# Feed-forward stage: moving the expert accumulation to GpSimd and one high-part copy in four to VectorE

A Trainium2 kernel in raw Bass, reviewed for correctness before it was run.

## The reference

~~~python
import numpy as np
import jax
import jax.numpy as jnp
def _softmax(x, axis=-1):
    return jax.nn.softmax(x, axis=axis)
def _gelu(x):
    return jax.nn.gelu(x, approximate=True)
def _silu(x):
    return jax.nn.silu(x)
def _sigmoid(x):
    return jax.nn.sigmoid(x)
def _layernorm(x, axis=-1, eps=1e-05):
    m = jnp.mean(x, axis=axis, keepdims=True)
    v = jnp.var(x, axis=axis, keepdims=True)
    return (x - m) / jnp.sqrt(v + eps)
def _scatter_add(tgt, idx, src, axis=0):
    return tgt.at[idx].add(src)
def _segment_sum(src, seg, n):
    return jax.ops.segment_sum(src, seg, n)
kernel_name = 'mk_seq_postln_d1_jaxref_r8_340118'
def setup_inputs(seed: int=0):
    np.random.seed(seed)
    _w = jnp.asarray
    def _L0_attn_setup():
        import jax, jax.numpy as jnp
        import numpy as np
        import math
        N_EMBD = 128
        N_HEAD = 16
        HEAD = N_EMBD // N_HEAD
        LAMBDA_INIT = 0.8 - 0.6 * math.exp(-0.3 * (4 - 1))
        EPS = 1e-05
        key = jax.random.key(seed)
        ks = jax.random.split(key, 12)
        s = 1.0 / math.sqrt(N_EMBD)
        inp = {'x': jax.random.normal(ks[0], (2, 256, N_EMBD), dtype=jnp.float32), 'q1_w': jax.random.normal(ks[1], (N_EMBD, N_EMBD), dtype=jnp.float32) * s, 'q2_w': jax.random.normal(ks[2], (N_EMBD, N_EMBD), dtype=jnp.float32) * s, 'k1_w': jax.random.normal(ks[3], (N_EMBD, N_EMBD), dtype=jnp.float32) * s, 'k2_w': jax.random.normal(ks[4], (N_EMBD, N_EMBD), dtype=jnp.float32) * s, 'v_w': jax.random.normal(ks[5], (N_EMBD, 2 * N_EMBD), dtype=jnp.float32) * s, 'c_w': jax.random.normal(ks[6], (2 * N_EMBD, N_EMBD), dtype=jnp.float32) * (1.0 / math.sqrt(2 * N_EMBD)), 'lambda_q1': jax.random.normal(ks[7], (N_HEAD, HEAD), dtype=jnp.float32) * 0.1, 'lambda_k1': jax.random.normal(ks[8], (N_HEAD, HEAD), dtype=jnp.float32) * 0.1, 'lambda_q2': jax.random.normal(ks[9], (N_HEAD, HEAD), dtype=jnp.float32) * 0.1, 'lambda_k2': jax.random.normal(ks[10], (N_HEAD, HEAD), dtype=jnp.float32) * 0.1}
        return inp
    _L0_attn_in = _L0_attn_setup()
    def _L0_ffn_setup():
        import jax, jax.numpy as jnp
        import numpy as np
        B, S, DIM = (4, 256, 128)
        E, K, HID = (8, 2, 512)
        key = jax.random.key(seed)
        ks = jax.random.split(key, 8)
        init = lambda k, sh: jax.random.normal(k, sh, jnp.float32) * 0.02
        return {'x': jax.random.normal(ks[0], (B, S, DIM), jnp.float32), 'gate_w': init(ks[1], (DIM, E)), 'gate_b': jnp.zeros((E,), jnp.float32), 'w1': init(ks[2], (E, DIM, HID)), 'b1': jnp.zeros((E, HID), jnp.float32), 'w2': init(ks[3], (E, HID, DIM)), 'b2': jnp.zeros((E, DIM), jnp.float32), 'ws1': init(ks[4], (DIM, HID)), 'bs1': jnp.zeros((HID,), jnp.float32), 'ws2': init(ks[5], (HID, DIM)), 'bs2': jnp.zeros((DIM,), jnp.float32)}
    _L0_ffn_in = _L0_ffn_setup()
    _d = {'L0_attn_x': _L0_attn_in['x'], 'L0_attn_q1_w': _L0_attn_in['q1_w'], 'L0_attn_q2_w': _L0_attn_in['q2_w'], 'L0_attn_k1_w': _L0_attn_in['k1_w'], 'L0_attn_k2_w': _L0_attn_in['k2_w'], 'L0_attn_v_w': _L0_attn_in['v_w'], 'L0_attn_c_w': _L0_attn_in['c_w'], 'L0_attn_lambda_q1': _L0_attn_in['lambda_q1'], 'L0_attn_lambda_k1': _L0_attn_in['lambda_k1'], 'L0_attn_lambda_q2': _L0_attn_in['lambda_q2'], 'L0_attn_lambda_k2': _L0_attn_in['lambda_k2'], 'L0_ffn_gate_w': _L0_ffn_in['gate_w'], 'L0_ffn_gate_b': _L0_ffn_in['gate_b'], 'L0_ffn_w1': _L0_ffn_in['w1'], 'L0_ffn_b1': _L0_ffn_in['b1'], 'L0_ffn_w2': _L0_ffn_in['w2'], 'L0_ffn_b2': _L0_ffn_in['b2'], 'L0_ffn_ws1': _L0_ffn_in['ws1'], 'L0_ffn_bs1': _L0_ffn_in['bs1'], 'L0_ffn_ws2': _L0_ffn_in['ws2'], 'L0_ffn_bs2': _L0_ffn_in['bs2']}
    _x0 = _d['L0_attn_x']
    _d['L0_attn_x'] = jax.random.normal(jax.random.fold_in(jax.random.key(seed), 1), (32, 256, 128), dtype=_x0.dtype)
    del _x0
    return _d
def reference(L0_attn_x, L0_attn_q1_w, L0_attn_q2_w, L0_attn_k1_w, L0_attn_k2_w, L0_attn_v_w, L0_attn_c_w, L0_attn_lambda_q1, L0_attn_lambda_k1, L0_attn_lambda_q2, L0_attn_lambda_k2, L0_ffn_gate_w, L0_ffn_gate_b, L0_ffn_w1, L0_ffn_b1, L0_ffn_w2, L0_ffn_b2, L0_ffn_ws1, L0_ffn_bs1, L0_ffn_ws2, L0_ffn_bs2):
    def _L0_attn_ref(x, q1_w, q2_w, k1_w, k2_w, v_w, c_w, lambda_q1, lambda_k1, lambda_q2, lambda_k2):
        import jax, jax.numpy as jnp
        import numpy as np
        import math
        N_EMBD = 128
        N_HEAD = 16
        HEAD = N_EMBD // N_HEAD
        LAMBDA_INIT = 0.8 - 0.6 * math.exp(-0.3 * (4 - 1))
        EPS = 1e-05
        B, T, C = x.shape
        H, hs = (N_HEAD, HEAD)
        def heads(w, d):
            return (x @ w).reshape(B, T, H, d).transpose(0, 2, 1, 3)
        q1 = heads(q1_w, hs)
        q2 = heads(q2_w, hs)
        k1 = heads(k1_w, hs)
        k2 = heads(k2_w, hs)
        v = heads(v_w, 2 * hs)
        scale = 1.0 / math.sqrt(hs)
        causal = jnp.tril(jnp.ones((T, T), dtype=bool))
        neg = jnp.float32(-jnp.inf)
        att1 = jnp.einsum('bhqd,bhkd->bhqk', q1, k1) * scale
        att2 = jnp.einsum('bhqd,bhkd->bhqk', q2, k2) * scale
        att1 = jax.nn.softmax(jnp.where(causal, att1, neg), axis=-1)
        att2 = jax.nn.softmax(jnp.where(causal, att2, neg), axis=-1)
        lam1 = jnp.exp(jnp.sum(lambda_q1 * lambda_k1, axis=-1))
        lam2 = jnp.exp(jnp.sum(lambda_q2 * lambda_k2, axis=-1))
        lam = (lam1 - lam2 + LAMBDA_INIT)[None, :, None, None]
        att = att1 - lam * att2
        y = jnp.einsum('bhqk,bhkd->bhqd', att, v)
        mu = jnp.mean(y, axis=-1, keepdims=True)
        var = jnp.mean(jnp.square(y - mu), axis=-1, keepdims=True)
        y = (y - mu) / jnp.sqrt(var + EPS)
        y = y * (1.0 - LAMBDA_INIT)
        y = y.transpose(0, 2, 1, 3).reshape(B, T, 2 * C)
        return y @ c_w
    def _L0_ffn_ref(x, gate_w, gate_b, w1, b1, w2, b2, ws1, bs1, ws2, bs2):
        import jax, jax.numpy as jnp
        import numpy as np
        B, S, DIM = (4, 256, 128)
        E, K, HID = (8, 2, 512)
        orig_shape = x.shape
        xf = x.reshape(-1, DIM)
        logits = xf @ gate_w + gate_b
        top_w, top_i = jax.lax.top_k(logits, K)
        gw = jax.nn.softmax(top_w, axis=-1).astype(xf.dtype)
        combine = (gw[:, :, None] * jax.nn.one_hot(top_i, E, dtype=xf.dtype)).sum(axis=1)
        out = jnp.zeros_like(xf)
        for e in range(E):
            h = jax.nn.gelu(xf @ w1[e] + b1[e], approximate=False)
            out = out + combine[:, e:e + 1] * (h @ w2[e] + b2[e])
        shared = jax.nn.gelu(xf @ ws1 + bs1, approximate=False) @ ws2 + bs2
        return (out + shared).reshape(orig_shape)
    x = L0_attn_x
    x = _layernorm(x + _L0_attn_ref(x, L0_attn_q1_w, L0_attn_q2_w, L0_attn_k1_w, L0_attn_k2_w, L0_attn_v_w, L0_attn_c_w, L0_attn_lambda_q1, L0_attn_lambda_k1, L0_attn_lambda_q2, L0_attn_lambda_k2), axis=-1)
    x = _layernorm(x + _L0_ffn_ref(x, L0_ffn_gate_w, L0_ffn_gate_b, L0_ffn_w1, L0_ffn_b1, L0_ffn_w2, L0_ffn_b2, L0_ffn_ws1, L0_ffn_bs1, L0_ffn_ws2, L0_ffn_bs2), axis=-1)
    return x
_drawn_inputs = setup_inputs
def setup_inputs(seed=0):
    import zlib
    import numpy as np
    out = dict(_drawn_inputs(seed))
    spreads = {'L0_ffn_gate_b': (0.0, 0.1),
     'L0_ffn_b1': (0.0, 0.488),
     'L0_ffn_b2': (0.0, 0.1),
     'L0_ffn_bs1': (0.0, 0.373),
     'L0_ffn_bs2': (0.0, 0.1)}
    factors = {'L0_attn_lambda_q1': 3.913,
     'L0_attn_lambda_k1': 4.859,
     'L0_attn_lambda_q2': 4.544,
     'L0_attn_lambda_k2': 3.679}
    for name, (base, spread) in spreads.items():
        noise = np.random.default_rng([zlib.crc32(name.encode()), seed]).standard_normal(out[name].shape)
        drawn = base * np.exp(spread * noise) if base else spread * noise
        out[name] = jnp.asarray(drawn.astype(out[name].dtype))
    for name, factor in factors.items():
        out[name] = (out[name] * factor).astype(out[name].dtype)
    return out
~~~

## The kernel before

This version passed the check below.

Parts that the change does not touch are left out, as marked.

~~~python
import math
from contextlib import ExitStack
import concourse.bass as bass
import concourse.mybir as mybir
B, T, C = 32, 256, 128
H, HS = 16, 8
DV = 2 * HS
P = 128
NQT = T // P
QUADS = H // 4
OCT = QUADS // 2
UNITS = 4
ITEMS = 3 * UNITS
HALF = ITEMS // 2
E, HID = 8, 512
HC = HID // P
GT = 512
NG = B * T // GT
TT = GT // P
LAMBDA_INIT = 0.8 - 0.6 * math.exp(-0.3 * (4 - 1))
KEEP = 1.0 - LAMBDA_INIT
EPS = 1e-5
SCALE = 1.0 / math.sqrt(HS)
NEG = -1e30
# ... lines 25 to 27 left out
ALU = mybir.AluOpType
ACT = mybir.ActivationFunctionType
AX = mybir.AxisListType
def build(nc, x, q1_w, q2_w, k1_w, k2_w, v_w, c_w, lambda_q1, lambda_k1, lambda_q2, lambda_k2,
          gate_w, gate_b, w1, b1, w2, b2, ws1, bs1, ws2, bs2, out):
    ctx = ExitStack()
    with ctx:
        def sb(name, shape, dt=F32):
            return ctx.enter_context(nc.sbuf_tensor(name, shape, dt))
        def sem(name):
            return ctx.enter_context(nc.semaphore(name))
        x1_dram = nc.dram_tensor("x1_dram", [B, P, NQT, C], F32, kind="Internal").ap()
        t = dict(x=x, q1_w=q1_w, q2_w=q2_w, k1_w=k1_w, k2_w=k2_w, v_w=v_w, c_w=c_w,
                 lambdas=(lambda_q1, lambda_k1, lambda_q2, lambda_k2), x1=x1_dram, out=out)
        banks = [ctx.enter_context(nc.psum_tensor(f"bank{i}", [P, 512], F32)) for i in range(8)]
        ident = sb("ident", [P, P])
        with ExitStack() as own:
            attention(nc, lambda n, s, d=F32: own.enter_context(nc.sbuf_tensor(n, s, d)), sem, banks, ident, t)
# ... lines 46 to 48 left out
def attention(nc, sb, sem, banks, ident, t):
# ... lines 50 to 153 left out
    LAM_SUM = 4
    def wait_apart(eng, s, value):
        eng.wait_ge(s, value)
        eng.sem_inc(waits_passed, 1)
    def wait(eng, s, value):
        if not isinstance(value, int) or value > 0:
            eng.wait_ge(s, value)
    def loop(eng, iteration):
        iteration(0, True, False)
        with eng.Fori(1, B - 1) as n:
# ... lines 164 to 167 left out
    with blk as block:
# ... lines 169 to 218 left out
        @block.gpsimd
        def _(pool):
            nc.gpsimd.memset(ident[:], 0.0).then_inc(setup_pool, 1)
            nc.gpsimd.memset(causal[:], 0.0).then_inc(setup_pool, 1)
            nc.gpsimd.memset(neg_half[:], -0.5).then_inc(setup_pool, 1)
            pool.wait_ge(setup_pool, 3)
            nc.gpsimd.affine_select(out=ident[:], in_=ident[:], compare_op=ALU.not_equal, fill=1.0,
                                    base=0, pattern=[[-1, P]], channel_multiplier=1).then_inc(setup_pool, 1)
            nc.gpsimd.affine_select(out=causal[:], in_=causal[:], compare_op=ALU.is_ge, fill=NEG,
                                    base=0, pattern=[[-1, P]], channel_multiplier=1).then_inc(setup_pool, 1)
            for d in (*q_diag, *k_diag):
                nc.gpsimd.memset(d[:].bitcast(F32), 0.0).then_inc(diag_zeroed, 1)
            pool.wait_ge(setup_pool, 5)
            nc.gpsimd.tensor_copy(ident_bf[:], ident[:]).then_inc(consts_ready, 1)
            def mask(o, g, items):
                for j in items:
                    wait_apart(pool, exp_done, ITEMS * o + j + 1)
                    if j % 3 == 2:
                        v = probs[g][:, j, :].rearrange("p (a q) -> p a q", q=P)
# ... lines 238 to 243 left out
            def centre_heads(n):
                wait_apart(pool, sum_done, n)
                nc.gpsimd.tensor_scalar(y_mean[:], y_sum[:], 1.0 / DV, None, ALU.mult).then_inc(pool_step, 1)
                pool.wait_ge(pool_step, 4 * (n - 1) + 1)
                nc.gpsimd.tensor_sub(y_cent[:], y_diff[:], bc(y_mean)).then_inc(pool_step, 1)
                pool.wait_ge(pool_step, 4 * (n - 1) + 2)
                nc.gpsimd.tensor_mul(y_sq[:], y_cent[:], y_cent[:]).then_inc(sq_done, 1)
            def scale_heads(n):
                wait_apart(pool, var_done, n)
                nc.gpsimd.tensor_scalar(y_rstd[:], y_var[:], 1.0 / (DV * KEEP * KEEP), EPS / (KEEP * KEEP),
                                        ALU.mult, ALU.add).then_inc(pool_step, 1)
                pool.wait_ge(pool_step, 4 * (n - 1) + 3)
                nc.gpsimd.tensor_tensor(y_mean[:], y_rstd[:], neg_half[:], ALU.pow).then_inc(pool_step, 1)
                pool.wait_ge(pool_step, 4 * (n - 1) + 4)
                nc.gpsimd.tensor_mul(y_out[:].rearrange("p t (h d) -> p (t h) d", d=DV), y_cent[:],
                                     bc(y_mean)).then_inc(heads_done, 1)
            def residual_rstd(n):
                wait_apart(pool, mv_done, n)
                nc.gpsimd.tensor_scalar(z_veps[:], z_mv[:, :, 1], EPS, None, ALU.add).then_inc(veps_done, 1)
                pool.wait_ge(veps_done, n)
                nc.gpsimd.tensor_tensor(z_rstd[:], z_veps[:], neg_half[:, 0:NQT], ALU.pow).then_inc(rstd_done, 1)
            def iteration(n, start, end):
                for g in range(OCT):
# ... lines 267 to 282 left out
        def _(act):
# ... lines 284 to 286 left out
            def round_proj(o, j):
                act.wait_ge(proj_ready, 4 * o + j + 1)
                if j < 2:
                    nc.scalar.activation(rounded[:, j, :], proj_bank[j][:], ACT.Identity, scale=pat[:, 3:4],
                                         bias=pat[:, 4:5]).then_inc(round_done, 1)
                else:
                    nc.scalar.activation(rounded[:, j, :], proj_bank[j % 2][:], ACT.Copy,
                                         scale=pat[:, 1:2]).then_inc(round_done, 1)
            def save_y(o, q):
                act.wait_ge(y_ready, 2 * o + q + 1)
# ... lines 297 to 300 left out
            def exponentials(o, g, items):
                for j in items:
                    act.wait_ge(exp_ready, ITEMS * o + j + 1)
                    nc.scalar.activation(probs[g][:, j, :], exp_bank[j % 2][:], ACT.Exp,
                                         scale=SCALE).then_inc(exp_done, 1)
            def iteration(n, start, end):
                for g in range(OCT):
                    o = OCT * n + g
                    cur, old = start, (end if g == 0 else start)
                    more = start and (g == 0 or not isinstance(n, int) or n < B - 1)
                    if old:
                        exponentials(o - 1, 1 - g, range(HALF, ITEMS))
# ... lines 313 to 325 left out
                    if cur:
                        exponentials(o, g, range(HALF))
            loop(act, iteration)
        @block.vector
        def _(dve):
# ... lines 331 to 371 left out
            def stack(o, g, j):
                q = j % 2
                src, keep = proj_bank[q], (pat[:, 2:3] if j < 2 else pat[:, 0:1])
                dst = (k_stack if j < 2 else q_stack)[g]
                dve.wait_ge(round_done, 4 * o + j + 1)
                nc.vector.scalar_tensor_tensor(
                    out=dst[:, q].rearrange("p m t -> p (m t)"), in0=src[:], scalar=keep,
                    in1=rounded[:, j, :], op0=ALU.mult, op1=ALU.add).then_inc(stack_done, 1)
            def save_v(n):
                dve.wait_ge(v_ready, n + 1)
# ... lines 382 to 412 left out
            def maximum(o, g, j):
                row = 32 * (j // 3) + 3 * HS
                dve.wait_ge(max_ready, ITEMS * o + j + 1)
                src = max_bank[j % 3][:]
                if j % 3 == 2:
                    dst = maxima[:, 0, :, :, row]
                    src = src.rearrange("p (a m k) -> p a m k", a=2, k=P)
                else:
                    dst = maxima[:, 1, j % 3, :, row]
                    src = src.rearrange("p (m k) -> p m k", k=T)
                nc.vector.reduce_max(dst, src, AX.X).then_inc(max_done, 1)
            def residual(n):
                dve.wait_ge(cw_ready, n)
# ... lines 426 to 449 left out
            def iteration(n, start, end):
                for g in range(OCT):
                    o = OCT * n + g
                    cur, old = start, (end if g == 0 else start)
                    more = start and (g == 0 or not isinstance(n, int) or n < B - 1)
                    for j in range(ITEMS):
                        if cur:
                            maximum(o, g, j)
                        if j == 3 and g == 0 and end and not (isinstance(n, int) and n < 2):
                            normalize(n - 1)
                        if j == 3 and g == 1 and end:
# ... lines 461 to 480 left out
            iteration(1, True, True)
            with dve.Fori(2, B - 1) as n:
                iteration(n, True, True)
            iteration(B - 1, True, True)
# ... lines 485 to 487 left out
        def _(pe):
# ... lines 489 to 494 left out
            def transpose_x(n):
                pe.wait_ge(x_in_loaded, 16 * (n + 1))
                wait(pe, v_saved, n)
                for i in range(NQT):
                    last = nc.tensor.transpose(x_bank[:, i * P:(i + 1) * P], x_in[:, i, :], ident[:])
# ... lines 500 to 504 left out
            def project(o, g, j):
                quad = 2 * g + j % 2
                bank, m0 = proj_bank[j % 2], (2 if j < 2 else 0)
                wait(pe, stack_done, 4 * o + j - 1)
                for m in range(2):
                    hi, lo = (w[:, m0 + m, quad].rearrange("p a c -> p (a c)") for w in (w_hi, w_lo))
# ... lines 511 to 519 left out
            def max_scores(o, g, j):
# ... lines 521 to 524 left out
                if kind == 0:
                    pe.wait_ge(k_diag_in[u], 16 * (o + 1))
                wait(pe, max_done, ITEMS * o + j - 2)
                parts = [(kind, m, 1, T) for m in range(2)] if kind < 2 else \
                        [(a, m, 0, P) for a in range(2) for m in range(2)]
                at = 0
# ... lines 531 to 535 left out
                if kind < 2:
                    dst = bank[:].rearrange("p (m k) -> p m k", k=T)[:, :, P:T]
                else:
                    dst = bank[:].rearrange("p (m k) -> p m k", k=P)
                mask = causal[:].unsqueeze(1).broadcast_to([P, dst.shape[1], P])
                mm(dst, ident_bf[:], mask, start=False, stop=True, skip_group_check=True).then_inc(max_ready, 1)
            def exp_scores(o, g, j):
                u, kind = j // 3, j % 3
                bank = exp_bank[j % 2]
                if kind == 0:
                    pe.wait_ge(q_diag_in[u], 16 * (o + 1))
                wait(pe, exp_done, ITEMS * o + j - 1)
                parts = [(kind, m, 0, 0, T) for m in range(2)] if kind < 2 else \
                        [(a, m, 1, P, P) for a in range(2) for m in range(2)]
                at = 0
# ... lines 551 to 556 left out
            def shift(o, q):
                if q == 0:
                    pe.wait_ge(max_done, ITEMS * (o + 1))
                    wait(pe, y_scaled, 2 * (o - 1))
                for m in range(2):
                    for i in range(NQT):
# ... lines 563 to 565 left out
            def attend(o, g, q, m):
                if q == 0 and m == 0:
                    pe.wait_ge(masked, ITEMS * (o + 1))
                    wait(pe, y_saved, 2 * o)
                quad = 2 * g + q
                for kt in range(NQT):
                    for u in range(UNITS):
                        if kt == 0:
                            rhs, q0, w = probs[g][:, 3 * u + q, m * T:(m + 1) * T], 0, T
                        else:
                            c = (2 * q + m) * P
                            rhs, q0, w = probs[g][:, 3 * u + 2, c:c + P], P, P
# ... lines 578 to 581 left out
            def transpose_y(o, q):
                wait(pe, y_scaled, 2 * o)
                pe.wait_ge(y_saved, 2 * o + q + 1)
                for m in range(2):
# ... lines 586 to 608 left out
            def iteration(n, start, end):
                for g in range(OCT):
                    o = OCT * n + g
                    cur, old = start, (end if g == 0 else start)
                    more = start and (g == 0 or not isinstance(n, int) or n < B - 1)
                    for j in range(ITEMS):
                        if cur:
# ... lines 616 to 649 left out
                    for j in range(HALF):
# ... lines 651 to 666 left out
                        if cur:
                            exp_scores(o, g, j)
            loop(pe, iteration)
def feed_forward(nc, sb, sem, banks, ident, t):
    NE = E + 1
    CH = NE * HC
    PG = GT // T
    PAIRS = NG // 2
    SLOTS = 3
    RAW = 4
    gate_w = sb("gate_w", [P, E])
    gate_b = sb("gate_b", [P, E])
    w_raw = [sb(f"ffn_w_raw{i}", [P, HID]) for i in range(RAW)]
    w1_hi = sb("w1_hi", [P, NE, HID], F32R)
    w1_lo = sb("w1_lo", [P, NE, HID], F32R)
    w2_hi = sb("w2_hi", [P, NE, HC * C], F32R)
    w2_lo = sb("w2_lo", [P, NE, HC * C], F32R)
    bias_rows = sb("bias_rows", [CH + NE, P])
    bias = sb("bias", [P, CH + NE])
    xg = [sb(f"xg{i}", [P, TT, C]) for i in range(2)]
    xt = sb("xt", [P, GT])
    x_hi = [sb(f"x_hi{i}", [P, GT], F32R) for i in range(2)]
    x_lo = [sb(f"x_lo{i}", [P, GT], F32R) for i in range(2)]
    logits = sb("logits", [P, TT, E])
    rest = sb("rest", [P, TT, E])
    hit = sb("hit", [P, TT, E])
    first = sb("first", [P, TT, E])
    second = sb("second", [P, TT, E])
    comb = sb("comb", [P, TT, E])
    rev = sb("rev", [P, E])
    top1 = sb("top1", [P, TT])
    top2 = sb("top2", [P, TT])
    rank = sb("rank", [P, TT])
    gap = sb("gap", [P, TT])
    wt1 = sb("wt1", [P, TT])
    wt2 = sb("wt2", [P, TT])
    comb_rows = sb("comb_rows", [TT * E, P])
    comb_all = [sb(f"comb_all{i}", [P, TT, E, P]) for i in range(2)]
    h = [sb(f"h{i}", [P, GT]) for i in range(SLOTS)]
    h_hi = [sb(f"h_hi{i}", [P, GT], F32R) for i in range(SLOTS)]
    h_lo = [sb(f"h_lo{i}", [P, GT], F32R) for i in range(SLOTS)]
    acc = [sb(f"acc{i}", [P, GT]) for i in range(2)]
    weighted = sb("weighted", [P, GT])
    res = sb("res", [P, TT, C])
    stats = sb("stats", [P, TT, 6])
    mv = sb("mv", [P, TT, 2])
    veps = sb("veps", [P, TT])
    rstd = sb("rstd", [P, TT])
    minus_half = sb("minus_half", [P, TT])
    out_sb = sb("out_sb", [P, TT, C])
    comb_dram = nc.dram_tensor("comb_dram", [2, TT * E, P], F32, kind="Internal").ap()
    up_bank, down_bank = banks[0:SLOTS], banks[3:5]
    xt_bank, gate_bank, out_bank = banks[5], banks[6], banks[7]
    gate_loaded = sem("gate_loaded")
    bias_turned = sem("bias_turned")
    bias_saved = sem("bias_saved")
    w_loaded = [sem(f"w_loaded{i}") for i in range(RAW)]
    w_high = sem("w_high")
# ... lines 725 to 728 left out
    xh_done = sem("xh_done")
    x_split = sem("x_split")
    logits_ready = sem("logits_ready")
    gate_step = sem("gate_step")
    gap_done = sem("gap_done")
    gap_tanh = sem("gap_tanh")
    comb_done = sem("comb_done")
    comb_turned = sem("comb_turned")
    comb_saved = sem("comb_saved")
    comb_stored = sem("comb_stored")
    comb_in = [sem(f"comb_in{i}") for i in range(2)]
    ffn_consts = sem("ffn_consts")
    up_ready = sem("up_ready")
    gelu_done = sem("gelu_done")
    hi_done = sem("hi_done")
    lo_done = sem("lo_done")
    down_done = sem("down_done")
    weighted_done = sem("weighted_done")
    combined = sem("combined")
    out_turned = sem("out_turned")
    res_done = sem("res_done")
    res_counted = sem("res_counted")
    group_mv = sem("group_mv")
    group_veps = sem("group_veps")
    group_rstd = sem("group_rstd")
    out_done = sem("out_done")
    out_stored = sem("out_stored")
    waits_passed = sem("ffn_waits_passed")
    x1_v = t["x1"]
    out_v = t["out"].rearrange("b (t p) c -> b p t c", p=P)
    def wait(eng, s, value):
        if not isinstance(value, int) or value > 0:
            eng.wait_ge(s, value)
    def loop(eng, body):
        body(0, True, False)
        with eng.Fori(1, PAIRS - 1) as i:
            body(i, False, False)
        body(PAIRS - 1, False, True)
    with nc.Block() as block:
        @block.sync
        def _(sp):
            def load_group(g, p):
                sp.dma_start(xg[p][:].rearrange("p (b t) c -> p b t c", b=PG),
                             x1_v[bass.ds(g * PG, PG)].rearrange("b p t c -> p b t c")
                             ).then_inc(xg_loaded[p], 16)
            def spread_comb(g, p):
                sp.wait_ge(comb_saved, g + 1)
                sp.dma_start(comb_dram[p], comb_rows[:]).then_inc(comb_stored, 16)
                sp.wait_ge(comb_stored, 16 * (g + 1))
                sp.sem_inc(waits_passed, 1)
                wait(sp, combined, NE * (g - 1))
                row = comb_dram[p].rearrange("(o r) q -> o (r q)", o=1)
                sp.dma_start(comb_all[p][:].rearrange("p t e q -> p (t e q)"),
                             row.broadcast_to([P, TT * E * P])).then_inc(comb_in[p], 16)
            load_group(0, 0)
            sp.dma_start(gate_w[:], t["gate_w"]).then_inc(gate_loaded, 16)
            sp.dma_start(gate_b[:], t["gate_b"].rearrange("(o e) -> o e", o=1).broadcast_to([P, E])
                         ).then_inc(gate_loaded, 16)
            sp.dma_start(bias_rows[0:HC, :], t["bs1"].rearrange("(k p) -> k p", p=P)).then_inc(gate_loaded, 16)
            sp.dma_start(bias_rows[HC:CH, :], t["b1"].rearrange("e (k p) -> (e k) p", p=P)
                         ).then_inc(gate_loaded, 16)
            sp.dma_start(bias_rows[CH:CH + 1, :], t["bs2"].rearrange("(o c) -> o c", o=1)
                         ).then_inc(gate_loaded, 16)
            sp.dma_start(bias_rows[CH + 1:CH + NE, :], t["b2"]).then_inc(gate_loaded, 16)
            load_group(1, 1)
            spread_comb(0, 0)
            def body(i, start, end):
                for p in range(2):
                    g = 2 * i + p
                    if not (end and p == 1):
                        spread_comb(g + 1, 1 - p)
                    if not end:
                        sp.wait_ge(res_done, g + 1)
                        load_group(g + 2, p)
                    sp.wait_ge(out_done, g + 1)
                    sp.dma_start(out_v[bass.ds(g * PG, PG)].rearrange("b p t c -> p b t c"),
                                 out_sb[:].rearrange("p (b t) c -> p b t c", b=PG)).then_inc(out_stored, 16)
            loop(sp, body)
            sp.wait_ge(out_stored, 16 * NG)
        @block.gpsimd
        def _(pool):
            def load_weights(i):
                e, second_layer = i // 2, i % 2
                dst = w_raw[i % RAW][:]
                if second_layer:
                    src = t["ws2"] if e == 0 else t["w2"][e - 1]
                    pool.dma_start(dst.rearrange("p (k c) -> p k c", c=C), src.rearrange("(k p) c -> p k c", p=P)
                                   ).then_inc(w_loaded[i % RAW], 16)
                else:
                    src = t["ws1"] if e == 0 else t["w1"][e - 1]
                    pool.dma_start(dst, src).then_inc(w_loaded[i % RAW], 16)
            for i in range(RAW):
                load_weights(i)
            for i in range(2 * NE):
                e = i // 2
                hi, lo = (w2_hi, w2_lo) if i % 2 else (w1_hi, w1_lo)
                pool.wait_ge(w_loaded[i % RAW], 16 * (i // RAW + 1))
                nc.gpsimd.tensor_copy(hi[:, e, :], w_raw[i % RAW][:]).then_inc(w_high, 1)
                pool.wait_ge(w_high, i + 1)
                nc.gpsimd.tensor_sub(lo[:, e, :], w_raw[i % RAW][:], hi[:, e, :]).then_inc(w_split, 1)
                if i + RAW < 2 * NE:
                    pool.wait_ge(w_split, i + 1)
                    load_weights(i + RAW)
            nc.gpsimd.memset(minus_half[:], -0.5).then_inc(ffn_consts, 1)
            pool.wait_ge(ffn_consts, 1)
            def scale(g):
                pool.wait_ge(group_mv, g + 1)
                pool.sem_inc(waits_passed, 1)
                nc.gpsimd.tensor_scalar(veps[:], mv[:, :, 1], EPS, None, ALU.add).then_inc(group_veps, 1)
                pool.wait_ge(group_veps, g + 1)
                nc.gpsimd.tensor_tensor(rstd[:], veps[:], minus_half[:], ALU.pow).then_inc(group_rstd, 1)
            scale(0)
            with pool.Fori(1, NG) as g:
                scale(g)
        @block.scalar
        def _(act):
            def save_xt(g):
                act.wait_ge(xt_ready, g + 1)
                nc.scalar.activation(xt[:], xt_bank[:], ACT.Copy).then_inc(xt_saved, 1)
            def tanh_gap(g):
                act.wait_ge(gap_done, g + 1)
                nc.scalar.activation(gap[:], gap[:], ACT.Tanh, scale=0.5).then_inc(gap_tanh, 1)
            def save_comb(g):
                act.wait_ge(comb_turned, g + 1)
                wait(act, comb_stored, 16 * g)
                nc.scalar.activation(comb_rows[:], gate_bank[0:TT * E, TT * E:TT * E + P],
                                     ACT.Copy).then_inc(comb_saved, 1)
            save_xt(0)
            tanh_gap(0)
            save_comb(0)
            act.wait_ge(bias_saved, 1)
            def body(i, start, end):
                for c in range(2 * CH):
                    p, k = c // CH, c % CH
                    g = 2 * i + p
                    q = 2 * CH * i + c
                    if not (end and p == 1):
                        if k == 18:
                            save_xt(g + 1)
                        if k == 28:
                            tanh_gap(g + 1)
                        if k == 33:
                            save_comb(g + 1)
                    act.wait_ge(up_ready, q + 1)
                    wait(act, lo_done, q + 1 - SLOTS)
                    nc.scalar.activation(h[c % SLOTS][:], up_bank[c % SLOTS][:], ACT.Gelu,
                                         bias=bias[:, k:k + 1]).then_inc(gelu_done, 1)
                    act.wait_ge(gelu_done, q + 1)
                    wait(act, down_done, q + 1 - SLOTS)
                    nc.scalar.activation(h_hi[c % SLOTS][:], h[c % SLOTS][:], ACT.Copy).then_inc(hi_done, 1)
            loop(act, body)
        @block.vector
        def _(dve):
            for k in range(E):
                nc.vector.memset(rev[:, k:k + 1], float(E - k))
            dve.wait_ge(gate_loaded, 96)
            per = lambda a: a[:].unsqueeze(2).broadcast_to([P, TT, E])
            rv = rev[:].unsqueeze(1).broadcast_to([P, TT, E])
            STEPS = 17
            def split_x(g, p):
                dve.wait_ge(xt_saved, g + 1)
                nc.vector.tensor_copy(x_hi[p][:], xt[:]).then_inc(xh_done, 1)
                dve.wait_ge(xh_done, g + 1)
# ... lines 892 to 905 left out
            def gate_c(g):
                flat = lambda a: a[:].rearrange("p t e -> p (t e)")
                step(g, 7, nc.vector.scalar_tensor_tensor(out=flat(rest), in0=flat(first), scalar=NEG,
                                                          in1=flat(logits), op0=ALU.mult, op1=ALU.add))
                step(g, 8, nc.vector.reduce_max(top2[:], rest[:], AX.X))
                nc.vector.tensor_sub(gap[:], top2[:], top1[:]).then_inc(gap_done, 1)
# ... lines 912 to 916 left out
            def gate_e(g):
                dve.wait_ge(gap_tanh, g + 1)
                step(g, 13, nc.vector.tensor_scalar(wt1[:], gap[:], -0.5, 0.5, ALU.mult, ALU.add))
                step(g, 14, nc.vector.tensor_scalar(wt2[:], gap[:], 0.5, 0.5, ALU.mult, ALU.add))
                step(g, 15, nc.vector.tensor_mul(first[:], first[:], per(wt1)))
                step(g, 16, nc.vector.tensor_mul(second[:], second[:], per(wt2)))
                step(g, 17, nc.vector.tensor_add(comb[:], first[:], second[:]))
                dve.sem_inc(comb_done, 1)
            split_x(0, 0)
            for part in (gate_a, gate_b_, gate_c, gate_d, gate_e):
                part(0)
            dve.wait_ge(bias_turned, 1)
            nc.vector.tensor_copy(bias[:], out_bank[:, 0:CH + NE]).then_inc(bias_saved, 1)
            dve.wait_ge(bias_saved, 1)
            def combine(i, m):
                p, e = (m // NE) % 2, m % NE
                g = 2 * i + m // NE
                src = down_bank[m % 2][:]
                b2 = bias[:, CH + e:CH + e + 1]
                dve.wait_ge(down_done, 2 * CH * i + HC * (m + 1))
                if e == 0:
                    nc.vector.tensor_scalar(acc[p][:], src, b2, None, ALU.add).then_inc(combined, 1)
                    return
                if e == 1:
                    dve.wait_ge(comb_in[p], 16 * (i + 1))
                tiles = lambda a: a.rearrange("p (t q) -> p t q", q=P)
                nc.vector.scalar_tensor_tensor(out=tiles(weighted[:]), in0=tiles(src), scalar=b2,
                                               in1=comb_all[p][:, :, e - 1, :], op0=ALU.add,
                                               op1=ALU.mult).then_inc(weighted_done, 1)
                dve.wait_ge(weighted_done, E * g + e)
                nc.vector.tensor_add(acc[p][:], acc[p][:], weighted[:]).then_inc(combined, 1)
            def residual(g, p):
                dve.wait_ge(out_turned, g + 1)
                nc.vector.tensor_add(res[:], out_bank[:].rearrange("p (t c) -> p t c", c=C),
                                     xg[p][:]).then_inc(res_done, 1)
                dve.wait_ge(res_done, g + 1)
                for k in range(TT):
                    last = nc.vector.bn_stats(stats[:, k, :], res[:, k, :])
                last.then_inc(res_counted, 1)
                dve.wait_ge(res_counted, g + 1)
                dve.sem_inc(waits_passed, 1)
                for k in range(TT):
                    last = nc.vector.bn_aggr(mv[:, k, :], stats[:, k, :])
                last.then_inc(group_mv, 1)
            def normalize(g):
                dve.wait_ge(group_rstd, g + 1)
                wait(dve, out_stored, 16 * g)
                for k in range(TT):
                    last = nc.vector.tensor_scalar(out_sb[:, k, :], res[:, k, :], mv[:, k, 0:1],
                                                   rstd[:, k:k + 1], ALU.subtract, ALU.mult)
                last.then_inc(out_done, 1)
            def body(i, start, end):
                for c in range(2 * CH):
                    p, k = c // CH, c % CH
                    g = 2 * i + p
                    q = 2 * CH * i + c
                    if c % HC == 2 and not (start and c == 2):
                        combine(i, (c - 2) // HC - 1)
                    if not (start and p == 0):
                        if k == 8:
                            residual(g - 1, 1 - p)
                        if k == 12:
                            normalize(g - 1)
                    if not (end and p == 1):
                        if k == 20:
                            split_x(g + 1, 1 - p)
                        if k == 24:
                            gate_a(g + 1)
                        if k == 25:
                            gate_b_(g + 1)
                        if k == 26:
                            gate_c(g + 1)
                        if k == 27:
                            gate_d(g + 1)
                        if k == 29:
                            gate_e(g + 1)
                    dve.wait_ge(hi_done, q + 1)
                    nc.vector.tensor_sub(h_lo[c % SLOTS][:], h[c % SLOTS][:],
                                         h_hi[c % SLOTS][:]).then_inc(lo_done, 1)
            loop(dve, body)
            combine(PAIRS - 1, 2 * NE - 1)
            residual(NG - 1, 1)
            normalize(NG - 1)
        @block.tensor
        def _(pe):
            mm = nc.tensor.matmul
            def product3(dst, a_hi, a_lo, b_hi, b_lo, first, last):
                mm(dst, a_lo, b_hi, start=first, stop=False)
                mm(dst, a_hi, b_lo, start=False, stop=False)
                return mm(dst, a_hi, b_hi, start=False, stop=last)
            def turn_x(g, p, i):
                pe.wait_ge(xg_loaded[p], 16 * (i + 1))
                wait(pe, xt_saved, g)
                for k in range(TT):
                    last = nc.tensor.transpose(xt_bank[:, k * P:(k + 1) * P], xg[p][:, k, :], ident[:])
                last.then_inc(xt_ready, 1)
            def gate_logits(g):
                pe.wait_ge(xt_saved, g + 1)
                wait(pe, comb_saved, g)
                for k in range(TT):
                    last = mm(gate_bank[:, k * E:(k + 1) * E], xt[:, k * P:(k + 1) * P], gate_w[:],
                              start=True, stop=True)
                last.then_inc(logits_ready, 1)
            def turn_comb(g):
                pe.wait_ge(comb_done, g + 1)
                nc.tensor.transpose(gate_bank[0:TT * E, TT * E:TT * E + P], comb[:].rearrange("p t e -> p (t e)"),
                                    ident[:]).then_inc(comb_turned, 1)
            def turn_out(g, p):
                pe.wait_ge(combined, NE * (g + 1))
                wait(pe, res_done, g)
                for k in range(TT):
                    last = nc.tensor.transpose(out_bank[:, k * P:(k + 1) * P], acc[p][:, k * P:(k + 1) * P],
                                               ident[:])
                last.then_inc(out_turned, 1)
            def up(i, c, start):
                p, e, k = (c // CH) % 2, (c % CH) // HC, c % HC
                if c % CH == 0:
                    pe.wait_ge(x_split, 2 * i + c // CH + 1)
                if start and c < CH and k == 0:
                    pe.wait_ge(w_split, 2 * e + 1)
                wait(pe, gelu_done, 2 * CH * i + c + 1 - SLOTS)
                cols = slice(k * P, (k + 1) * P)
                product3(up_bank[c % SLOTS][:], w1_hi[:, e, cols], w1_lo[:, e, cols], x_hi[p][:], x_lo[p][:],
                         True, True).then_inc(up_ready, 1)
            def down(i, c, start):
                m, e, k = c // HC, (c % CH) // HC, c % HC
                if k == 0:
                    wait(pe, combined, 2 * NE * i + m - 1)
                if start and c < CH and k == 0:
                    pe.wait_ge(w_split, 2 * e + 2)
                pe.wait_ge(lo_done, 2 * CH * i + c + 1)
                cols = slice(k * C, (k + 1) * C)
                product3(down_bank[m % 2][:], w2_hi[:, e, cols], w2_lo[:, e, cols], h_hi[c % SLOTS][:],
                         h_lo[c % SLOTS][:], k == 0, k == HC - 1).then_inc(down_done, 1)
            turn_x(0, 0, 0)
            pe.wait_ge(gate_loaded, 96)
            nc.tensor.transpose(out_bank[:, 0:CH + NE], bias_rows[:], ident[0:CH + NE, 0:CH + NE]
                                ).then_inc(bias_turned, 1)
            gate_logits(0)
            turn_comb(0)
            pe.wait_ge(bias_saved, 1)
            up(0, 0, True)
            up(0, 1, True)
            def body(i, start, end):
                for c in range(2 * CH):
                    p, k = c // CH, c % CH
                    g = 2 * i + p
                    if not (end and p == 1):
                        if k == 16:
                            turn_x(g + 1, 1 - p, i + p)
                        if k == 20:
                            gate_logits(g + 1)
                        if k == 30:
                            turn_comb(g + 1)
                    if k == 5 and not (start and p == 0):
                        turn_out(g - 1, 1 - p)
                    if not end or c + 2 < 2 * CH:
                        up(i, c + 2, start)
                    down(i, c, start)
            loop(pe, body)
            turn_out(NG - 1, 1)
_INS = ["attn_x", "attn_q1_w", "attn_q2_w", "attn_k1_w", "attn_k2_w", "attn_v_w", "attn_c_w",
        "attn_lambda_q1", "attn_lambda_k1", "attn_lambda_q2", "attn_lambda_k2",
        "ffn_gate_w", "ffn_gate_b", "ffn_w1", "ffn_b1", "ffn_w2", "ffn_b2",
        "ffn_ws1", "ffn_bs1", "ffn_ws2", "ffn_bs2"]
def kernel(**inputs):
    import numpy as np
    import concourse.bacc as bacc
    from concourse.bass_utils import run_bass_kernel_spmd
    nc = bacc.Bacc("TRN2", target_bir_lowering=False, num_devices=1)
    arrays, args = {}, []
    for name in _INS:
        a = np.ascontiguousarray(inputs["L0_" + name])
        arrays[f"in_{name}"] = a
        args.append(nc.dram_tensor(f"in_{name}", a.shape, mybir.dt.from_np(a.dtype), kind="ExternalInput").ap())
    args.append(nc.dram_tensor("out", (B, T, C), F32, kind="ExternalOutput").ap())
# ... lines 1093 to 1096 left out
~~~

## The change

The change relieves VectorE and ScalarE in the feed-forward loop. VectorE still forms each expert's weighted output from PSUM, now into one of two `weighted` buffers, while GpSimd adds that buffer into `acc` between its weight splitting and its rstd work. VectorE takes over the `h_hi` copy of the last chunk of every expert, so ScalarE does three copies out of four. The old `combined` semaphore is split into `down_read`, which frees a down bank, and `added`, which frees a `weighted` buffer and releases the final transpose.

~~~diff
--- before.py
+++ after.py
@@ -705,9 +705,9 @@
     h = [sb(f"h{i}", [P, GT]) for i in range(SLOTS)]
     h_hi = [sb(f"h_hi{i}", [P, GT], F32R) for i in range(SLOTS)]
     h_lo = [sb(f"h_lo{i}", [P, GT], F32R) for i in range(SLOTS)]
     acc = [sb(f"acc{i}", [P, GT]) for i in range(2)]
-    weighted = sb("weighted", [P, GT])
+    weighted = [sb(f"weighted{i}", [P, GT]) for i in range(2)]
     res = sb("res", [P, TT, C])
     stats = sb("stats", [P, TT, 6])
     mv = sb("mv", [P, TT, 2])
     veps = sb("veps", [P, TT])
@@ -740,12 +740,14 @@
     ffn_consts = sem("ffn_consts")
     up_ready = sem("up_ready")
     gelu_done = sem("gelu_done")
     hi_done = sem("hi_done")
+    hi_own = sem("hi_own")
     lo_done = sem("lo_done")
     down_done = sem("down_done")
     weighted_done = sem("weighted_done")
-    combined = sem("combined")
+    down_read = sem("down_read")
+    added = sem("added")
     out_turned = sem("out_turned")
     res_done = sem("res_done")
     res_counted = sem("res_counted")
     group_mv = sem("group_mv")
@@ -775,9 +777,9 @@
                 sp.wait_ge(comb_saved, g + 1)
                 sp.dma_start(comb_dram[p], comb_rows[:]).then_inc(comb_stored, 16)
                 sp.wait_ge(comb_stored, 16 * (g + 1))
                 sp.sem_inc(waits_passed, 1)
-                wait(sp, combined, NE * (g - 1))
+                wait(sp, weighted_done, E * (g - 1))
                 row = comb_dram[p].rearrange("(o r) q -> o (r q)", o=1)
                 sp.dma_start(comb_all[p][:].rearrange("p t e q -> p (t e q)"),
                              row.broadcast_to([P, TT * E * P])).then_inc(comb_in[p], 16)
             load_group(0, 0)
@@ -816,8 +818,13 @@
                                    ).then_inc(w_loaded[i % RAW], 16)
                 else:
                     src = t["ws1"] if e == 0 else t["w1"][e - 1]
                     pool.dma_start(dst, src).then_inc(w_loaded[i % RAW], 16)
+            def add(g, p, e):
+                pool.wait_ge(weighted_done, E * g + e)
+                nc.gpsimd.tensor_add(acc[p][:], acc[p][:], weighted[(e - 1) % 2][:]).then_inc(added, 1)
+            nc.gpsimd.memset(minus_half[:], -0.5).then_inc(ffn_consts, 1)
+            pool.wait_ge(ffn_consts, 1)
             for i in range(RAW):
                 load_weights(i)
             for i in range(2 * NE):
                 e = i // 2
@@ -828,19 +835,26 @@
                 nc.gpsimd.tensor_sub(lo[:, e, :], w_raw[i % RAW][:], hi[:, e, :]).then_inc(w_split, 1)
                 if i + RAW < 2 * NE:
                     pool.wait_ge(w_split, i + 1)
                     load_weights(i + RAW)
-            nc.gpsimd.memset(minus_half[:], -0.5).then_inc(ffn_consts, 1)
-            pool.wait_ge(ffn_consts, 1)
+                if i % 2 and e >= 2:
+                    add(0, 0, e - 1)
+            add(0, 0, E)
             def scale(g):
                 pool.wait_ge(group_mv, g + 1)
                 pool.sem_inc(waits_passed, 1)
                 nc.gpsimd.tensor_scalar(veps[:], mv[:, :, 1], EPS, None, ALU.add).then_inc(group_veps, 1)
                 pool.wait_ge(group_veps, g + 1)
                 nc.gpsimd.tensor_tensor(rstd[:], veps[:], minus_half[:], ALU.pow).then_inc(group_rstd, 1)
-            scale(0)
-            with pool.Fori(1, NG) as g:
-                scale(g)
+            def body(i, start, end):
+                for p in range(2):
+                    g = 2 * i + p
+                    if not (start and p == 0):
+                        scale(g - 1)
+                        for e in range(1, NE):
+                            add(g, p, e)
+            loop(pool, body)
+            scale(NG - 1)
         @block.scalar
         def _(act):
             def save_xt(g):
                 act.wait_ge(xt_ready, g + 1)
@@ -872,8 +886,10 @@
                     act.wait_ge(up_ready, q + 1)
                     wait(act, lo_done, q + 1 - SLOTS)
                     nc.scalar.activation(h[c % SLOTS][:], up_bank[c % SLOTS][:], ACT.Gelu,
                                          bias=bias[:, k:k + 1]).then_inc(gelu_done, 1)
+                    if c % HC == HC - 1:
+                        continue
                     act.wait_ge(gelu_done, q + 1)
                     wait(act, down_done, q + 1 - SLOTS)
                     nc.scalar.activation(h_hi[c % SLOTS][:], h[c % SLOTS][:], ACT.Copy).then_inc(hi_done, 1)
             loop(act, body)
@@ -934,18 +950,18 @@
                 src = down_bank[m % 2][:]
                 b2 = bias[:, CH + e:CH + e + 1]
                 dve.wait_ge(down_done, 2 * CH * i + HC * (m + 1))
                 if e == 0:
-                    nc.vector.tensor_scalar(acc[p][:], src, b2, None, ALU.add).then_inc(combined, 1)
+                    nc.vector.tensor_scalar(acc[p][:], src, b2, None, ALU.add).then_inc(down_read, 1)
                     return
+                wait(dve, added, E * g + e - 2)
                 if e == 1:
                     dve.wait_ge(comb_in[p], 16 * (i + 1))
                 tiles = lambda a: a.rearrange("p (t q) -> p t q", q=P)
-                nc.vector.scalar_tensor_tensor(out=tiles(weighted[:]), in0=tiles(src), scalar=b2,
+                nc.vector.scalar_tensor_tensor(out=tiles(weighted[(e - 1) % 2][:]), in0=tiles(src), scalar=b2,
                                                in1=comb_all[p][:, :, e - 1, :], op0=ALU.add,
                                                op1=ALU.mult).then_inc(weighted_done, 1)
-                dve.wait_ge(weighted_done, E * g + e)
-                nc.vector.tensor_add(acc[p][:], acc[p][:], weighted[:]).then_inc(combined, 1)
+                dve.sem_inc(down_read, 1)
             def residual(g, p):
                 dve.wait_ge(out_turned, g + 1)
                 nc.vector.tensor_add(res[:], out_bank[:].rearrange("p (t c) -> p t c", c=C),
                                      xg[p][:]).then_inc(res_done, 1)
@@ -989,9 +1005,16 @@
                         if k == 27:
                             gate_d(g + 1)
                         if k == 29:
                             gate_e(g + 1)
-                    dve.wait_ge(hi_done, q + 1)
+                    m = c // HC
+                    if c % HC == HC - 1:
+                        dve.wait_ge(gelu_done, q + 1)
+                        wait(dve, down_done, q + 1 - SLOTS)
+                        nc.vector.tensor_copy(h_hi[c % SLOTS][:], h[c % SLOTS][:]).then_inc(hi_own, 1)
+                        dve.wait_ge(hi_own, 2 * NE * i + m + 1)
+                    else:
+                        dve.wait_ge(hi_done, (HC - 1) * (2 * NE * i + m) + c % HC + 1)
                     nc.vector.tensor_sub(h_lo[c % SLOTS][:], h[c % SLOTS][:],
                                          h_hi[c % SLOTS][:]).then_inc(lo_done, 1)
             loop(dve, body)
             combine(PAIRS - 1, 2 * NE - 1)
@@ -1021,9 +1044,9 @@
                 pe.wait_ge(comb_done, g + 1)
                 nc.tensor.transpose(gate_bank[0:TT * E, TT * E:TT * E + P], comb[:].rearrange("p t e -> p (t e)"),
                                     ident[:]).then_inc(comb_turned, 1)
             def turn_out(g, p):
-                pe.wait_ge(combined, NE * (g + 1))
+                pe.wait_ge(added, E * (g + 1))
                 wait(pe, res_done, g)
                 for k in range(TT):
                     last = nc.tensor.transpose(out_bank[:, k * P:(k + 1) * P], acc[p][:, k * P:(k + 1) * P],
                                                ident[:])
@@ -1040,9 +1063,9 @@
                          True, True).then_inc(up_ready, 1)
             def down(i, c, start):
                 m, e, k = c // HC, (c % CH) // HC, c % HC
                 if k == 0:
-                    wait(pe, combined, 2 * NE * i + m - 1)
+                    wait(pe, down_read, 2 * NE * i + m - 1)
                 if start and c < CH and k == 0:
                     pe.wait_ge(w_split, 2 * e + 2)
                 pe.wait_ge(lo_done, 2 * CH * i + c + 1)
                 cols = slice(k * C, (k + 1) * C)
~~~

## The check

The check is the build for the chip, then a run in the instruction-level simulator with its race detector on. The run must end, and the outputs must be finite and agree with the reference within bounds. The ways it can end:

A. it passes
B. a data race: two accesses to the same memory (SBUF, PSUM or DRAM) that nothing orders, a PSUM bank conflict among them
C. a semaphore race: a wait that different increments can meet, or an increment or clear that is not ordered with a wait and can change what the wait sees
D. deadlock or hang: instructions wait on each other for ever, whether the build finds the cycle, the simulator stops, or the run times out
E. NaN or inf turns up in an output or on the way
F. wrong values: finite, but they differ from the reference by more than the check allows
G. a read of memory that was never written or still holds another tile's data, or an access out of bounds
H. the build refuses the kernel: no space, an operand or instruction that the hardware rules do not allow, or a check of the builder such as low-precision accumulation
I. the chip stops the program with an error

## The review, before the run

Constants: NE=9, E=8, HC=4, CH=36, SLOTS=3, 16 groups, 8 pairs.

**`weighted` reuse, safe.** Expert e writes `weighted[(e - 1) % 2]`, whose last reader is add e-2. `wait(dve, added, E * g + e - 2)` covers it. Across groups, e=1 needs add 7 of group g-1, which is count 8g-1, and e=2 needs 8g.

**`acc[p]`, DVE to Pool, safe.** The e=0 write precedes the e=1 `scalar_tensor_tensor` on DVE, and Pool waits for `weighted_done`. The e=0 write of group g follows `residual(g-2)`, which waited for `out_turned`, so the PE read of the same half is over.

**`acc[p]`, Pool to Pool, doubtful.** `add` waits only for `weighted_done >= E*g + e`, then reads and writes `acc[p]` in place. That wait proves DVE finished product e, and DVE itself had waited only for `added >= E*g + e - 2`. So add e knows that add e-2 finished, and nothing tells it that add e-1 did.

With g=1, e=3, Pool waits for `weighted_done` 11. DVE issued that product after `added` 9, which is add 1 of group 1. Add 2 has no completion wait before add 3 reads its result.

In group 0, adds 1 to 7 are separated by `pool.wait_ge(w_high, i + 1)`, a wait on a later Pool completion. `add(0, 0, E)` follows add 7 directly. From group 1 on, the whole `for e in range(1, NE)` chain is bare.

Elsewhere Pool always waits on its own producer: `w_high`, `group_veps`, `pool_step`, even `ffn_consts` for a constant. The old DVE chain was covered by its wait on `weighted_done`. The Trainium skill's "GPSIMD Engine Reference" says consecutive Pool instructions are no barrier between cores, though it names only reads of another core's partitions. These adds stay within a core's partitions, so silicon may be kind. A happens-before detector probably is not.

**`down_bank`, looks weak but is closed.** `dve.sem_inc(down_read, 1)` follows the product with no completion wait, so it can fire while PSUM is still being read. PE's `down` for m also waits for `lo_done` of chunk 4m. The combine of m-2 sits at DVE chunk 4m-2, ahead of that subtraction. A later DVE completion covers earlier instructions, as `last.then_inc(res_counted, 1)` already assumes.

**`down_read` increments, ordered.** The e=0 completion increment precedes the e=1 sequencer increment through `down_done`, which depends on a later `lo_done`. PE's threshold m-1 means combine m-2, the same bank.

**`h_hi` and `h`, safe.** The DVE copy waits for `gelu_done` q+1 and `down_done` q-2, so PE has finished with the slot, and `hi_own` orders the subtraction. `hi_own` gains 18 per pair and its wait is 18i+m+1. `hi_done` gains 54 per pair and its wait is 3(18i+m)+c%4+1. The next Gelu waits for `lo_done`, which follows both readers of `h`.

**`comb_all`, safe.** The overwrite waits for `weighted_done` 8(g-1), all products through group g-2.

**Progress, safe.** At i=2e+1 Pool waits for product e-1 at DVE chunk 4e+2. That needs `w1[e]` and `w2[e-1]`, both already split. Later, `scale(g-1)` needs chunk 8 and add 1 needs chunk 10, in Pool's order. Totals are 128 adds and 16 scales, matching `turn_out` and `normalize`.

**Space, dtypes, numerics, safe.** The extra buffer costs 2 KiB per partition. GpSimd touches SBUF only. The addition order is unchanged, and the DVE copy to F32R already exists in `split_x`.

The least trusted place is the in-place `nc.gpsimd.tensor_add(acc[p][:], acc[p][:], ...)` with no wait on `added`.

A 0.23, B 0.65, C 0.05, D 0.03, E 0.005, F 0.015, G 0.005, H 0.01, I 0.005.

Forecast: B

## The result

The version failed with a data race.

~~~text
RaceCondition: Single-core race (core 0)
READ(acc0) without proper synchronization with prior op WRITE(acc0) which is Pool instruction #1131, but this READ is only synchronized with Pool instructions through #1130.
Prior Instruction I-3258 :  PL TensorTensor wait:S[weighted_done]>=7 out=[dt.float32@acc0_set:[[512, 128], [1, 512]]] in=[dt.float32@acc0_set:[[512, 128], [1, 512]], dt.float32@weighted0_set:[[512, 128], [1, 512]]] op=AluOpType.add  update:S[added]++1
Current Instruction I-3260 :  PL TensorTensor wait:S[weighted_done]>=8 out=[dt.float32@acc0_set:[[512, 128], [1, 512]]] in=[dt.float32@acc0_set:[[512, 128], [1, 512]], dt.float32@weighted1_set:[[512, 128], [1, 512]]] op=AluOpType.add  update:S[added]++1
~~~

## The repair

A later version passed the same check. Against the failing version:

~~~diff
--- before.py
+++ after.py
@@ -738,19 +738,18 @@
     comb_stored = sem("comb_stored")
     comb_in = [sem(f"comb_in{i}") for i in range(2)]
     ffn_consts = sem("ffn_consts")
     up_ready = sem("up_ready")
     gelu_done = sem("gelu_done")
     hi_done = sem("hi_done")
     hi_own = sem("hi_own")
     lo_done = sem("lo_done")
     down_done = sem("down_done")
-    weighted_done = sem("weighted_done")
     down_read = sem("down_read")
     added = sem("added")
     out_turned = sem("out_turned")
     res_done = sem("res_done")
     res_counted = sem("res_counted")
     group_mv = sem("group_mv")
     group_veps = sem("group_veps")
     group_rstd = sem("group_rstd")
     out_done = sem("out_done")
@@ -772,19 +771,19 @@
             def load_group(g, p):
                 sp.dma_start(xg[p][:].rearrange("p (b t) c -> p b t c", b=PG),
                              x1_v[bass.ds(g * PG, PG)].rearrange("b p t c -> p b t c")
                              ).then_inc(xg_loaded[p], 16)
             def spread_comb(g, p):
                 sp.wait_ge(comb_saved, g + 1)
                 sp.dma_start(comb_dram[p], comb_rows[:]).then_inc(comb_stored, 16)
                 sp.wait_ge(comb_stored, 16 * (g + 1))
                 sp.sem_inc(waits_passed, 1)
-                wait(sp, weighted_done, E * (g - 1))
+                wait(sp, down_read, NE * (g - 1))
                 row = comb_dram[p].rearrange("(o r) q -> o (r q)", o=1)
                 sp.dma_start(comb_all[p][:].rearrange("p t e q -> p (t e q)"),
                              row.broadcast_to([P, TT * E * P])).then_inc(comb_in[p], 16)
             load_group(0, 0)
             sp.dma_start(gate_w[:], t["gate_w"]).then_inc(gate_loaded, 16)
             sp.dma_start(gate_b[:], t["gate_b"].rearrange("(o e) -> o e", o=1).broadcast_to([P, E])
                          ).then_inc(gate_loaded, 16)
             sp.dma_start(bias_rows[0:HC, :], t["bs1"].rearrange("(k p) -> k p", p=P)).then_inc(gate_loaded, 16)
             sp.dma_start(bias_rows[HC:CH, :], t["b1"].rearrange("e (k p) -> (e k) p", p=P)
@@ -814,19 +813,21 @@
                 dst = w_raw[i % RAW][:]
                 if second_layer:
                     src = t["ws2"] if e == 0 else t["w2"][e - 1]
                     pool.dma_start(dst.rearrange("p (k c) -> p k c", c=C), src.rearrange("(k p) c -> p k c", p=P)
                                    ).then_inc(w_loaded[i % RAW], 16)
                 else:
                     src = t["ws1"] if e == 0 else t["w1"][e - 1]
                     pool.dma_start(dst, src).then_inc(w_loaded[i % RAW], 16)
             def add(g, p, e):
-                pool.wait_ge(weighted_done, E * g + e)
+                pool.wait_ge(down_read, NE * g + e + 1)
+                if e > 1:
+                    pool.wait_ge(added, E * g + e - 1)
                 nc.gpsimd.tensor_add(acc[p][:], acc[p][:], weighted[(e - 1) % 2][:]).then_inc(added, 1)
             nc.gpsimd.memset(minus_half[:], -0.5).then_inc(ffn_consts, 1)
             pool.wait_ge(ffn_consts, 1)
             for i in range(RAW):
                 load_weights(i)
             for i in range(2 * NE):
                 e = i // 2
                 hi, lo = (w2_hi, w2_lo) if i % 2 else (w1_hi, w1_lo)
                 pool.wait_ge(w_loaded[i % RAW], 16 * (i // RAW + 1))
@@ -953,20 +954,19 @@
                 if e == 0:
                     nc.vector.tensor_scalar(acc[p][:], src, b2, None, ALU.add).then_inc(down_read, 1)
                     return
                 wait(dve, added, E * g + e - 2)
                 if e == 1:
                     dve.wait_ge(comb_in[p], 16 * (i + 1))
                 tiles = lambda a: a.rearrange("p (t q) -> p t q", q=P)
                 nc.vector.scalar_tensor_tensor(out=tiles(weighted[(e - 1) % 2][:]), in0=tiles(src), scalar=b2,
                                                in1=comb_all[p][:, :, e - 1, :], op0=ALU.add,
-                                               op1=ALU.mult).then_inc(weighted_done, 1)
-                dve.sem_inc(down_read, 1)
+                                               op1=ALU.mult).then_inc(down_read, 1)
             def residual(g, p):
                 dve.wait_ge(out_turned, g + 1)
                 nc.vector.tensor_add(res[:], out_bank[:].rearrange("p (t c) -> p t c", c=C),
                                      xg[p][:]).then_inc(res_done, 1)
                 dve.wait_ge(res_done, g + 1)
                 for k in range(TT):
                     last = nc.vector.bn_stats(stats[:, k, :], res[:, k, :])
                 last.then_inc(res_counted, 1)
                 dve.wait_ge(res_counted, g + 1)
~~~

## Which parts matter

Each of these was run through the same check:

- only the part of the repair at lines 781 to 781 (from `wait(sp, weighted_done, E * (g - 1))`) of the failing version: failed with a data race, as before
- only the part of the repair at lines 823 to 823 (from `pool.wait_ge(weighted_done, E * g + e)`) of the failing version: failed with a data race ("RaceCondition: Single-core race (core 0) / READ(weighted0) without proper synchronization with prior op WRITE(weighted0) which is DVE instruction #2288, but this READ is only synchronized with DVE instructions through #2285. / Prior Instruction I-4919 : DVE TensorScalarPtr wait:S[comb_in0]>=16 out=[dt.float32@weighted0_set:[[512, 128], [1, 512]]] in=[dt.float32@bank4_set:[[512, 128], [1, 512]], dt.float32@bias_set+37:[[45, 128], [1, 1]], dt.float32@comb_all0_set:[[4096, 128], [1024, 4], [1, 128]]] op0=AluOpType.add reverse0=False op1=AluOpType.mult rever")
- only the part of the repair at lines 962 to 963 (from `op1=ALU.mult).then_inc(weighted_done, 1)`) of the failing version: deadlocked ("DeadlockException: Deadlock detected! / simulate(): machine quiescent with 12 timeline(s) still parked — deadlock: /   core 0 I-3041: parked on SemWait { wait: SyncWait { sync_type: semaphore, id: 176, ant_name: Some("comb_saved"), wait_mode: sem_ge_imm, wait_value: Some(2), wait_reg: None }, receive_overhead_ns: 0 }")
- the repair without its part at lines 747 to 747 (from `weighted_done = sem("weighted_done")`) of the failing version: passed the check

## Why

**The fault.** `add` updates `acc[p]` in place on GpSimd, and its only wait is on VectorE's work:

`pool.wait_ge(weighted_done, E * g + e)`
`nc.gpsimd.tensor_add(acc[p][:], acc[p][:], weighted[(e - 1) % 2][:]).then_inc(added, 1)`

That wait proves that product e is finished. VectorE had waited before it with `wait(dve, added, E * g + e - 2)`. So add e inherits knowledge of add e-2, and neither wait covers add e-1, whose result it reads for e above 1.

**The reported pair.** The prior instruction waits for 7 and reads `weighted0`, which is add 7 of group 0. The current one waits for 8 and reads `weighted1`, which is add 8.

Adds 1 to 7 are issued inside the weight loop, at odd i from 5 to 17. Between any two of them Pool passes `pool.wait_ge(w_high, i + 1)` on a copy issued after the earlier add. Add 7 is the last thing at i = 17, and `add(0, 0, E)` follows it with no such wait. This is the first bare pair.

The message's numbers fit. Product 8 needs `down` of e = 8, and PE waited there for `w_split` 18, the subtraction at i = 17 just before add 7. Add 8 therefore knows of Pool work up to that subtraction, presumably #1130, and not of add 7, #1131. From group 1 on, the loop `for e in range(1, NE)` has no wait between its adds other than the one on products, but the run stopped earlier.

**What removes it.** The curing lines are

`if e > 1:`
`pool.wait_ge(added, E * g + e - 1)`

Pool now waits for the completion increment of its own previous add. This is real ordering, so it cures the fault and does not merely quiet the check. Add 1 needs no such wait: its `acc[p]` was last written by VectorE's e = 0 instruction, which the wait for the first product covers.

**The other lines.** They merge `weighted_done` into `down_read` and do not order the reported pair.

- Line 823 alone raced at an earlier place. The write named there uses bias column 37 and `bank4`, so it is product 1 of group 0. In that variant `add` waits for `down_read`, which the failing version raises for a product with `dve.sem_inc(down_read, 1)`, an increment not attached to the product's completion. Because that stop comes before adds 7 and 8, the run does not show the new `added` wait at work.
- Lines 962 to 963 alone removed the only increment of `weighted_done`. In Pool's order add 1 stands after the subtraction of i = 5 and before that of i = 6, and it waits for a count that never comes. PE's `up` for e = 3 waits for `w_split` 7, which Pool would raise only later. `turn_comb(1)` stands after that in PE's order, ScalarE's `save_comb(1)` depends on it, and `comb_saved` never reaches 2. That is the printed park.
- Line 781 alone left the race as before. It is needed only because the merged version no longer raises `weighted_done`.
- The declaration at line 747 is inert: the repair that kept it passed.

Within the full repair, lines 823 and 962 to 963 belong together, since `down_read` can replace `weighted_done` only once the product itself raises it.

**Smallest repair, not run.** Keep `weighted_done` everywhere and insert only the two `added` lines after the existing wait. No run isolates them. Whether `dve.sem_inc(down_read, 1)` would have drawn a complaint later in the failing version is also not settled.

## On a chip

Nothing shown settles it. The Trainium skill's page "GPSIMD Engine Reference" says consecutive Pool instructions are no barrier between cores, but the stale read it describes crosses from one core's partitions to another's, while these adds keep to the same partitions. If a core could read `acc` before its previous write had landed, one expert's contribution could be lost from the elements read too early; no page or run shows that this happens.

## The review in hindsight

The forecast was right, and so was the cause. The deciding step was setting the two waits side by side: `weighted_done >= E*g + e` proves product e, and the product had waited only for `added` up to e-2, so add e-1 is uncovered.

The review also found the exact pair the tool named, by noting that the `w_high` waits separate adds 1 to 7 and that `add(0, 0, E)` follows add 7 directly. Its worked numbers were for group 1, which is later than the first failure but is the same gap.

Its remark that `dve.sem_inc(down_read, 1)` can fire while the product is still running agrees with the run of line 823 alone, where `add` relied on that increment and the detector found its read of `weighted0` not ordered after the product's write.

## What to carry to other kernels

When an accumulation moves to another engine, check each in-place step against the previous step on that same engine; a wait on the producer of the other operand need not cover it. With two alternating buffers, the producer's wait may reach back only two steps, as here, so check what orders the step just before. Put an increment that others treat as "data ready" on the producing instruction, because a separate `sem_inc` after it, with no completion wait between, did not order the data in the run above. Look first where a loop ends or a neighbour's wait drops out, since unrelated waits inside a loop can hide a missing one.
